# Edge time features averaged per node, fused update, top-1 expert layer

A Trainium2 kernel in raw Bass, and a series of changes to it. Each change is traced through the code, then its result is given.

The PE turns edge attributes into time features in `tf_p`, ACT moves them to a ring, and they are scattered into DRAM by the block of their node in `src`; the PE then sums sorted pieces per node into `sums` with one-hot matmuls. The DVE divides the sums by their counts into `tmean`, five groups of five blocks are transposed and copied into `combT`, and `fuse` and `up` produce the node update and router logits. DVE adds the update to `token`, picks one expert per node, and sorted tokens pass through the experts' two layers in tiles. All engines run their own programs; counting semaphores such as `mean_ready`, `mt_done`, `mt_copied`, `fu_ready`, `up_done` and `oh_used` order every hand-over of SBUF and PSUM buffers.

## The inputs

The reference program's inputs, by name, type and shape:

~~~text
x: float32 [3125, 256]
src: int32 [50000]
dst: int32 [50000]
edge_attr_32: float32 [50000, 32]
L0_gnn_W_down: float32 [64, 256]
L0_gnn_b_down: float32 [64]
L0_gnn_W_time: float32 [64, 32]
L0_gnn_b_time: float32 [64]
L0_gnn_W_fusion: float32 [64, 128]
L0_gnn_b_fusion: float32 [64]
L0_gnn_W_up: float32 [256, 64]
L0_gnn_b_up: float32 [256]
L0_ffn_router_w: float32 [32, 256]
L0_ffn_router_b: float32 [32]
L0_ffn_W1: float32 [32, 256, 64]
L0_ffn_b1: float32 [32, 64]
L0_ffn_W2: float32 [32, 64, 256]
L0_ffn_b2: float32 [32, 256]
~~~

## The kernel

This version passes the check below. Parts that the changes do not touch are left out, as marked.

~~~python
from contextlib import ExitStack
import numpy as np
import concourse.bass as bass
from concourse import mybir
P = 128
NODES, CH, EDGES, ED = 3125, 256, 50000, 32
AD = 64
EXPERTS = 32
NB = -(-NODES // P)
CHUNKS, PAIRS, BATCH = 7, 4, 7
CT = PAIRS * 2 * BATCH
ET = CHUNKS * CT
GRP, GRPS = 4, 5
PIECE = GRPS * GRP
ST = PAIRS * PIECE
assert ET * P >= EDGES and ST >= CT + NB - 1 and ST <= P
ROW = AD + 2
PER_BANK, SLOT = 7, 72
BANK = 512
XT = NB + EXPERTS - 1
PRE = 5
NG = NB // PRE
PRE_HALVES = range(0, 2), range(2, PRE)
assert NB % PRE == 0
UP = AD + EXPERTS + 1
RING = 8
TROW = CH + 2
NO_NODE = NB * P - 1
assert NO_NODE >= NODES
EPS = 1e-5
f32, bf16, i32, u32 = mybir.dt.float32, mybir.dt.bfloat16, mybir.dt.int32, mybir.dt.uint32
ALU, ACT = mybir.AluOpType, mybir.ActivationFunctionType
AXX = mybir.AxisListType.X
ds = bass.ds
class Count:
    def __init__(self, eng, sem):
        self.eng, self.sem, self.n = eng, sem, 0
    def after(self, ins):
        ins.then_inc(self.sem, 1)
        self.n = self.n + 1
        self.eng.wait_ge(self.sem, self.n)
    def loop(self, i, start, stop, steps, body):
        n0 = self.n
        self.n = n0 + (i - start) * steps
        base = self.n
        body(i)
        self.n = n0 + (stop - start) * steps
def program(nc, x, src, attr_3, attr_1, wd_t, bd, wt_t, bt, wf_t, bf, wu_t, bu, wu_b, rw_t, rb, w1, b1, w2, b2, out):
    ctx = ExitStack()
    with ctx:
        def sb(name, shape, dt=f32):
            return ctx.enter_context(nc.sbuf_tensor(name, shape, dt))
        def sem(name):
            return ctx.enter_context(nc.semaphore(name))
        edges_sorted = nc.dram_tensor("edges_sorted", (CHUNKS * P * ST, ROW), f32, kind="Internal").ap()
        tokens = nc.dram_tensor("tokens", (NB * P, TROW), f32, kind="Internal").ap()
# ... lines 57 to 89 left out
        off = sb("off", [P, 1])
        attr_sb = sb("attr_sb", [3 * ED + 1, 2, 3 * P])
        ring = sb("ring", [P, 2, BATCH * ROW])
        idx_ring = sb("idx_ring", [P, 2, BATCH], u32)
# ... lines 94 to 97 left out
        bd_sb = sb("bd_sb", [AD, 1])
        wt_sb = sb("wt_sb", [3 * ED + 1, 3 * AD])
        wf_sb = sb("wf_sb", [P, AD])
        bf_sb = sb("bf_sb", [AD, 1])
        wu_sb = sb("wu_sb", [UP, CH + 2 * EXPERTS])
        wub_sb = sb("wub_sb", [P, 2, UP])
        rw_sb = sb("rw_sb", [P, 2, EXPERTS])
        rwc = wd_sb[:, :, AD:AD + EXPERTS]
        rb_sb = sb("rb_sb", [P, EXPERTS])
        b1_sb = sb("b1_sb", [P, EXPERTS * AD])
        w1_sb = sb("w1_sb", [P, EXPERTS * 2 * AD])
        w2_sb = sb("w2_sb", [AD + 1, EXPERTS * CH])
        token = sb("token", [P, NB, TROW])
        xs = token[:, :, 0:CH]
        nrm = sb("nrm", [P, PRE, CH])
        tmean = sb("tmean", [P, NB * AD])
        combT = sb("combT", [P, NB * P])
        mean5 = sb("mean5", [P, PRE, 2 * AD])
        stats = sb("stats", [P, PRE, 6])
        mv5 = sb("mv5", [P, PRE, 2])
        mv = sb("mv", [P, NB, 2])
        rstd = sb("rstd", [P, NB])
        gain = sb("gain", [P, NB])
        rcount = sb("rcount", [P, NB])
        xT = sb("xT", [P, 3, 2 * P])
        lgT_all = sb("lgT_all", [P, NB * P])
        lgT = lgT_all[0:AD + EXPERTS, :]
        fT = sb("fT", [UP, PRE * P])
        hT = sb("hT", [AD + 1, 2 * P])
        parts = sb("parts", [P, NB, 2 * EXPERTS])
        logits_sb = parts[:, :, EXPERTS:2 * EXPERTS]
        top = sb("top", [P, NB])
        from_last = sb("from_last", [P, EXPERTS])
        hid = sb("hid", [P, 2, AD])
        tok_in = sb("tok_in", [P, RING, TROW])
        place_oh = combT[:, 0:NB * P // 2].bitcast(bf16)
        tok_res = combT[:, 0:RING * CH].rearrange("p (r c) -> p r c", r=RING)
        lefts = lgT_all[:, 0:NB * XT].bitcast(bf16).rearrange("p (b k t) -> p b k t", b=NB, k=2)
        perm = sb("perm", [P, XT], u32)
        perm_f = sb("perm_f", [P, XT])
        sums = ctx.enter_context(nc.psum_tensor("sums", [P, 4 * BANK], f32))
        tfp = ctx.enter_context(nc.psum_tensor("tfp", [P, 2 * BANK], f32))
        trp = ctx.enter_context(nc.psum_tensor("trp", [P, BANK], f32))
        mmp = ctx.enter_context(nc.psum_tensor("mmp", [P, BANK], f32))
        banks = [sums[:, k * BANK:(k + 1) * BANK] for k in range(4)]
        tf_p = [tfp[:, h * BANK:(h + 1) * BANK] for h in range(2)]
        HALF = PRE * P // 2
        fused_p = [mmp[0:AD, 0:HALF], trp[0:AD, 0:HALF]]
# ... lines 146 to 148 left out
        nf_p = banks[0][0:AD + EXPERTS, 0:P]
        tok_p = [b[:, 0:2 * P] for b in tf_p]
        hid_p = [b[:, 0:AD] for b in (mmp, trp)]
        hT_p = [b[0:AD, 0:P] for b in banks[2:4]]
# ... lines 153 to 186 left out
        def settled(eng):
            eng.sem_inc(passed[eng.engine], 1)
        passed = {eng.engine: sem(f"passed_{name}") for name, eng in
                  (("dve", nc.vector), ("pool", nc.gpsimd), ("pe", nc.tensor))}
        def expert_steps(eng, step, group=None, after=3):
            def steps(t, n=RING):
                for r in range(n):
                    if r % 4 == 0:
                        values = (group(t + r),) if group else ()
                    step(t + r, r, *values)
            steps(0)
            steps(RING)
            with eng.Fori(2, XT // RING) as m:
                steps(m * RING)
            steps(XT, after)
        LATE = 4 + 4 * 3
        block = ctx.enter_context(nc.Block())
        @block.sync
        def _(sp):
            sp.dma_start(src_i[:, :], src.rearrange("(p t) -> p t", p=P)).then_inc(src_in, 16)
            def clear(c, i):
                dst = edges_sorted[:, :].rearrange("(c p j) f -> c p (j f)", c=CHUNKS, p=P)
                sp.dma_start(dst[ds(c, 1), :, i * PIECE * ROW:(i + 1) * PIECE * ROW].rearrange("o p n -> (o p) n"),
                             empty_row[:, :]).then_inc(cleared, 16)
            def attributes(q, first=False):
                for h in range(2):
                    if not first:
                        sp.wait_ge(tf_done[h], q)
                    sp.dma_start(attr_sb[0:3 * ED, h, 0:2 * P], attr_3[:, ds((2 * q + h) * 2 * P, 2 * P)]).then_inc(attr_in[h], 16)
                    sp.dma_start(attr_sb[0:ED, h, 2 * P:3 * P], attr_1[:, ds((2 * q + h) * P, P)]).then_inc(attr_in[h], 16)
            def load_piece(c, i):
                if i == 0:
                    for h in range(2):
                        sp.wait_ge(scattered[h], BATCH * 16 * PAIRS * (c + 1))
                sp.wait_ge(oh_used[-1], 1 + PAIRS * c + i)
                sp.dma_start(edges_sb[:, i % 2, :], edges_sorted[:, :].rearrange("(c p j) f -> c p (j f)", c=CHUNKS, p=P)
                             [ds(c, 1), :, i * PIECE * ROW:(i + 1) * PIECE * ROW].rearrange("o p n -> (o p) n")
                             ).then_inc(edges_in[i % 2], 16)
# ... lines 225 to 229 left out
            for k in range(3):
                sp.dma_start(wt_sb[k * ED:(k + 1) * ED, k * AD:(k + 1) * AD], wt_t).then_inc(gw_in, 16)
                sp.dma_start(wt_sb[3 * ED:3 * ED + 1, k * AD:(k + 1) * AD], bt).then_inc(gw_in, 16)
            sp.dma_start(bt_sb[:, :], bt).then_inc(gw_in, 16)
            sp.dma_start(xs[:, :, :], x.rearrange("(b p) c -> p b c", p=P)).then_inc(x_in, 16)
# ... lines 235 to 253 left out
            sp.dma_start(b1_sb[:, :], b1.to_broadcast([P, EXPERTS * AD])).then_inc(late_in, 16)
            def stage(s, ahead=None, first=False, last=False):
                for i in range(PAIRS):
                    if i == PAIRS - 1 and not last or i < PAIRS - 1 and not first:
                        attributes(PAIRS * s + i + 1)
                    if ahead:
                        ahead(s, i)
                    if i == 0:
                        load_piece(s - 1, 0)
                        load_piece(s - 1, 1)
                    elif i < PAIRS - 1:
                        load_piece(s - 1, i + 1)
            def clear_next(s, i):
                if i == 0:
                    sp.wait_ge(cleared, 16 * PAIRS * (s + 2))
                clear(s + 2, i)
# ... lines 270 to 285 left out
            with sp.Fori(0, NG) as g:
                sp.wait_ge(tok_built, 2 * (g + 1))
                sp.wait_ge(x1_ready, 1 + PRE * (g + 1))
                sp.dma_start(tokens[ds(g * (PRE * P), PRE * P), :].rearrange("(b p) c -> p b c", p=P),
                             token[:, ds(g * PRE, PRE), :]).then_inc(tok_out, 16)
        @block.gpsimd
        def _(pool):
# ... lines 293 to 299 left out
            pool.iota(part_i[:, :], pattern=[[1, 1]], base=0, channel_multiplier=1).then_inc(consts, 1)
            pool.memset(ident[:, :], 0.0).then_inc(pool_step, 1)
            pool.memset(before[:, :], 0.0).then_inc(pool_step, 1)
            pool.wait_ge(pool_step, 4)
# ... lines 304 to 318 left out
            pool.wait_ge(perm_ready, 1)
            pool.wait_ge(tok_out, 16 * NG)
            def gather(t):
                pool.indirect_dma_start(tok_in[:, t % RING, :], None, tokens[:, :],
                                        bass.IndirectOffsetOnAxis(ap=perm[:, t:t + 1], axis=0)).then_inc(tok_loaded[t % RING], 16)
# ... lines 324 to 335 left out
        def _(act):
            def batches(q, first=False, between=lambda h: None):
                for h in range(2):
                    act.wait_ge(tf_done[h], q + 1)
# ... lines 340 to 342 left out
                    act.activation(r[:, :, 0:AD], tfp[:, h * BANK:h * BANK + BATCH * AD].rearrange("p (j f) -> p j f", f=AD),
                                   ACT.Relu).then_inc(ring_ready[h], 1)
                    act.activation(r[:, :, ROW - 1], lo[:, ds((2 * q + h) * BATCH, BATCH)], ACT.Copy).then_inc(ring_ready[h], 1)
                    act.activation(idx_ring[:, h, :], rows_i[:, ds((2 * q + h) * BATCH, BATCH)], ACT.Copy
                                   ).then_inc(ring_ready[h], 1)
                    between(h)
            def stdev(ready, blocks):
                act.wait_ge(var_ready, ready)
                act.activation(rstd[:, blocks], mv[:, blocks, 1], ACT.Sqrt, bias=epsb[:, 0:1]).then_inc(std_ready, 1)
            def stdev_x1(g):
                stdev(NG + g + 1, ds(g * PRE, PRE))
            act.wait_ge(ones_set, 1)
            act.wait_ge(rows_ready, 1)
            def prepare_group(g):
                def norm(r):
                    act.wait_ge(tr_done, 1 + g * PRE + r + 1)
                    act.activation(xT[:, r % 3, :], trp[:, 0:2 * P], ACT.Copy).then_inc(tr_copied, 1)
                def features(r):
                    b = g * PRE + r
                    act.wait_ge(nf_done, b + 1)
                    act.activation(combT[0:AD, ds(b * P, P)], nf_p[0:AD, :], ACT.Relu, bias=bd_sb[:, 0:1]).then_inc(nf_ready, 1)
                    act.activation(lgT[AD:AD + EXPERTS, ds(b * P, P)], nf_p[AD:AD + EXPERTS, :], ACT.Copy).then_inc(lg_kept, 1)
                def half(h):
                    if h == 0:
                        norm(0)
                    for r in PRE_HALVES[h]:
                        if r + 1 < PRE:
                            norm(r + 1)
                        features(r)
                return half
            batches(0, first=True)
            batches(1)
            stdev(NG, slice(0, NB))
            act.wait_ge(mw_in, 16 * 6)
            with act.Fori(2, PAIRS) as i:
                batches(i, between=prepare_group(i - 2))
            act.wait_ge(rows_ready, 2)
            batches(PAIRS, between=prepare_group(2))
            batches(PAIRS + 1, between=prepare_group(3))
            batches(PAIRS + 2, between=prepare_group(4))
            batches(PAIRS + 3)
            act.wait_ge(rows_ready, 3)
            batches(2 * PAIRS)
            with act.Fori(2, CHUNKS - 1) as s:
                with act.Fori(0, PAIRS - 1) as i:
                    batches(PAIRS * s + i + 1)
                act.wait_ge(rows_ready, s + 2)
                batches(PAIRS * (s + 1))
            with act.Fori(PAIRS * (CHUNKS - 1) + 1, PAIRS * CHUNKS) as q:
                batches(q)
            act.wait_ge(late_in, 16 * LATE)
            act.wait_ge(lg_kept, 1 + NB)
            def means_transposed(g):
                act.wait_ge(mt_done, 1 + g + 1)
                act.activation(combT[AD:P, ds(g * PRE * P, 4 * P)], tf_p[0][AD:P, :], ACT.Copy).then_inc(mt_copied, 1)
                act.activation(combT[AD:P, ds((g * PRE + 4) * P, P)], tf_p[1][AD:P, 0:P], ACT.Copy).then_inc(mt_copied, 1)
            def fused(g):
                act.wait_ge(fu_done, g + 1)
                act.wait_ge(up_done, 1 + PRE * g)
                act.activation(fT[AD:AD + EXPERTS, :], lgT[AD:AD + EXPERTS, ds(g * (PRE * P), PRE * P)], ACT.Copy).then_inc(fu_ready, 1)
                for k, half in enumerate(fused_p):
                    act.activation(fT[0:AD, k * HALF:(k + 1) * HALF], half, ACT.Relu, bias=bf_sb[:, 0:1]).then_inc(fu_ready, 1)
            means_transposed(0)
            fused(0)
            means_transposed(1)
            with act.Fori(1, NG - 1) as g:
                fused(g)
                means_transposed(g + 1)
                stdev_x1(g - 1)
            fused(NG - 1)
            stdev_x1(NG - 2)
            stdev_x1(NG - 1)
            def step(t, r):
                h = r % 2
                if not (isinstance(t, int) and t >= XT):
                    act.wait_ge(tok_tr, t + 1)
                    if not (isinstance(t, int) and t < 2):
                        act.wait_ge(hid_done, t - 1)
                    act.activation(xT[:, h, :], tok_p[h], ACT.Copy).then_inc(tok_trc, 1)
                j = t - 2
                if not (isinstance(t, int) and (j < 0 or j >= XT)):
                    act.wait_ge(ht_done, j + 1)
                    if not (isinstance(t, int) and j < 2):
                        act.wait_ge(o_done, j - 1)
                    act.activation(hT[0:AD, h * P:(h + 1) * P], hT_p[h], ACT.Relu).then_inc(ht_ready, 1)
            expert_steps(act, step)
        @block.vector
        def _(dve):
            st = Count(dve, dve_step)
            V = nc.vector
            dve.wait_ge(consts, 3)
            V.memset(wt_sb[:, :], 0.0).then_inc(wt_zero, 1)
            V.memset(wu_sb[:, :], 0.0).then_inc(wu_zero, 1)
            V.memset(ones[:, :], 1.0).then_inc(dve_step, 1)
            V.memset(attr_sb[3 * ED:3 * ED + 1, :, :], 1.0).then_inc(dve_step, 1)
            V.memset(ring[:, :, :].rearrange("p h (j f) -> p h j f", f=ROW)[:, :, :, AD], 1.0).then_inc(dve_step, 1)
            V.memset(hT[AD:AD + 1, :], 1.0).then_inc(dve_step, 1)
            V.memset(epsb[:, :], EPS).then_inc(dve_step, 1)
            V.memset(cend[:, 0:1], 0.0).then_inc(dve_step, 1)
            V.memset(slot_w[:, :], float(SLOT)).then_inc(dve_step, 1)
            V.tensor_copy(iota[:, :], iota_i[:, :]).then_inc(dve_step, 1)
            V.tensor_copy(part[:, :], part_i[:, :]).then_inc(dve_step, 1)
            st.n = 9
            dve.wait_ge(dve_step, st.n)
            V.memset(slot_w[:, PER_BANK - 1:NB:PER_BANK], float(BANK - (PER_BANK - 1) * SLOT)).then_inc(ones_set, 1)
            dve.wait_ge(ones_set, 1)
            V.memset(mean5[:, :, :], 0.0).then_inc(ones_set, 1)
            V.memset(fT[UP - 1:UP, :], 1.0).then_inc(ones_set, 1)
            V.tensor_scalar(blocks_left[:, :], iota[:, 0:NB], -1.0, float(NB - 1), ALU.mult, ALU.add).then_inc(ones_set, 1)
            V.tensor_scalar(parts_left[:, :], part[:, :], -1.0, float(P - 1), ALU.mult, ALU.add).then_inc(ones_set, 1)
            V.tensor_scalar(from_last[:, :], iota[:, 0:EXPERTS], -1.0, float(EXPERTS), ALU.mult, ALU.add).then_inc(ones_set, 1)
            dve.wait_ge(src_in, 16)
            st.after(V.tensor_scalar(tmp_i[:, :], src_i[:, :], 7, None, ALU.logical_shift_right))
            st.after(V.tensor_copy(blk[:, :], tmp_i[:, :]))
            st.after(V.tensor_scalar(tmp_i[:, :], src_i[:, :], P - 1, None, ALU.bitwise_and))
            st.after(V.tensor_copy(lo[:, :], tmp_i[:, :]))
            flat = lambda a: a.rearrange("p b t -> p (b t)")
            def ranking(key, n, w, c, row_of, weight, last, table_out):
                oh = flat(onehot[:, :, :])[:, 0:w * n].rearrange("p (b t) -> p b t", t=n)
                cu = flat(cum[:, :, :])[:, 0:w * n].rearrange("p (b t) -> p b t", t=n)
                def count():
                    st.after(V.tensor_tensor(oh, key.rearrange("p (o t) -> p o t", o=1).to_broadcast([P, w, n]),
                                             iota[:, 0:w].rearrange("p (b o) -> p b o", o=1).to_broadcast([P, w, n]),
                                             ALU.is_equal))
                    st.after(V.tensor_tensor_scan(flat(cu), ones[:, 0:1].to_broadcast([P, w * n]), flat(oh), 0.0,
                                                  ALU.mult, ALU.add))
                    st.after(V.tensor_copy(cend[:, 1:w + 1], cu[:, :, n - 1]))
                    V.tensor_tensor(cnt[:, 0:w], cend[:, 1:w + 1], cend[:, 0:w], ALU.subtract).then_inc(cnt_ready, 1)
                def place():
# ... lines 472 to 475 left out
                    st.after(V.tensor_tensor_scan(tend[:, 0:w], ones[:, 0:1].to_broadcast([P, w]), nt[:, 0:w], 0.0,
                                                  ALU.mult, ALU.add))
                    st.after(V.tensor_tensor(base[:, 0:w], tend[:, 0:w], nt[:, 0:w], ALU.subtract))
                    st.after(V.scalar_tensor_tensor(base[:, 0:w], base[:, 0:w], float(P), before_p[:, 0:w], ALU.mult, ALU.add))
                    st.after(V.scalar_tensor_tensor(base[:, 0:w], base[:, 0:w], -1.0, cend[:, 0:w], ALU.add, ALU.subtract))
                    st.after(V.tensor_scalar(le[:, 0:w], tend[:, 0:w], part[:, 0:1], None, ALU.is_le))
                    st.after(V.tensor_tensor(le[:, 0:w], le[:, 0:w], weight, ALU.mult))
                    V.reduce_sum(off[:, :], le[:, 0:w], axis=AXX).then_inc(off_ready, 1)
                    st.after(V.tensor_tensor(cu, cu, base[:, 0:w].rearrange("p (b o) -> p b o", o=1).to_broadcast([P, w, n]),
# ... lines 485 to 488 left out
                def tabulate():
                    dve.wait_ge(off_row, c + 1)
                    V.tensor_scalar(table_out, table_p, last, None, ALU.min).then_inc(table_ready, 1)
                return count, place, tabulate
            def rank_edges(c):
                def rows():
                    st.after(V.tensor_copy(pos_i[:, :], pos[:, 0:CT]))
                    st.after(V.tensor_scalar(pos_h[:, :], pos_i[:, :], 7, None, ALU.logical_shift_right))
                    st.after(V.tensor_scalar(pos_l[:, :], pos_i[:, :], P - 1, None, ALU.bitwise_and))
                    st.after(V.tensor_scalar(pos_l[:, :], pos_l[:, :], float(ST), None, ALU.mult))
                    st.after(V.tensor_tensor(pos[:, 0:CT], pos_l[:, :], pos_h[:, :], ALU.add))
                    V.tensor_tensor(rows_i[:, ds(c * CT, CT)], pos[:, 0:CT], chunk_base[:, ds(c, 1)].to_broadcast([P, CT]),
                                    ALU.add).then_inc(rows_ready, 1)
# ... lines 502 to 511 left out
            for k in range(2):
                V.scalar_tensor_tensor(rwc[:, k, :], rw_sum, -1.0 / CH, rw_sb[:, k, :], ALU.mult, ALU.add).then_inc(rwc_ready, 1)
            dve.wait_ge(x_in, 16)
            def block_stats(b, r):
                settled(dve)
                V.bn_stats(stats[:, r, :], xs[:, ds(b, 1), :].rearrange("p o c -> p (o c)")).then_inc(dve_step, 1)
            def group_stats(g):
                st.n = st.n + PRE
                dve.wait_ge(dve_step, st.n)
                settled(dve)
                for r in range(PRE):
                    V.bn_aggr(mv5[:, r, :], stats[:, r, :]).then_inc(dve_step, 1)
                st.n = st.n + PRE
                dve.wait_ge(dve_step, st.n)
                V.tensor_copy(mv[:, ds(PRE * g, PRE), :], mv5[:, :, :]).then_inc(var_ready, 1)
            with dve.Fori(0, NG) as g:
                def all_stats(g):
                    for r in range(PRE):
                        block_stats(PRE * g + r, r)
                    group_stats(g)
# ... lines 532 to 538 left out
            V.tensor_copy(wu_sb[AD:AD + EXPERTS, CH + EXPERTS:CH + 2 * EXPERTS], ident[AD:AD + EXPERTS, AD:AD + EXPERTS]
                          ).then_inc(wur_ready, 1)
            def normed(to, b, ready):
                xb = xs[:, ds(b, 1), :].rearrange("p o c -> p (o c)")
                V.tensor_scalar(to, xb, mv[:, ds(b, 1), 0], rstd[:, ds(b, 1)], ALU.subtract, ALU.mult).then_inc(ready, 1)
                return xb
            with dve.Fori(0, NG) as g:
                def norm(g):
                    dve.wait_ge(tr_done, 1 + PRE * g)
                    for r in range(PRE):
                        normed(nrm[:, r, :], PRE * g + r, xn_ready)
                    dve.wait_ge(xn_ready, PRE * g + PRE)
                    group = xs[:, ds(PRE * g, PRE), :]
                    st.after(V.tensor_tensor(group, group, nrm[:, :, :], ALU.add))
# ... lines 553 to 555 left out
            def node_onehots(c, i):
                n = PAIRS * c + i
                dve.wait_ge(edges_in[i % 2], 16 * (PAIRS // 2 * c + i // 2 + 1))
                for r in range(GRPS):
                    dve.wait_ge(oh_used[r], 2 + n)
                    rows = edges_sb[:, i % 2, r * GRP * ROW:(r + 1) * GRP * ROW].rearrange("p (j f) -> p j f", f=ROW)
                    V.tensor_tensor(node_oh[:, r, :].rearrange("p (j n) -> p j n", n=P),
                                    rows[:, :, ROW - 1:ROW].to_broadcast([P, GRP, P]),
                                    iota[:, :].rearrange("p (o n) -> p o n", o=1).to_broadcast([P, GRP, P]),
                                    ALU.is_equal).then_inc(oh_ready[r], 1)
            with dve.Fori(1, CHUNKS - 2) as s:
                def mid(s):
                    parts = rank_edges(s + 2)
                    for i in range(PAIRS):
                        node_onehots(s - 1, i)
                        if i < len(parts):
                            parts[i]()
                st.loop(s, 1, CHUNKS - 2, steps, mid)
            for c in range(CHUNKS - 3, CHUNKS):
                for i in range(PAIRS):
                    node_onehots(c, i)
            for r in range(GRPS):
                dve.wait_ge(oh_used[r], 2 + PAIRS * CHUNKS)
            dve.wait_ge(nf_ready, 1 + NB)
            for k in range(4):
                a, z = k * PER_BANK, min(NB, (k + 1) * PER_BANK)
                sl = slots[:, k, 0:(z - a) * SLOT].rearrange("p (b f) -> p b f", f=SLOT)
                st.after(V.tensor_scalar(rcount[:, a:z], sl[:, :, AD], 1.0, None, ALU.max))
            st.after(V.reciprocal(rcount[:, :], rcount[:, :]))
            for k in range(4):
                a, z = k * PER_BANK, min(NB, (k + 1) * PER_BANK)
                sl = slots[:, k, 0:(z - a) * SLOT].rearrange("p (b f) -> p b f", f=SLOT)
                st.after(V.tensor_tensor(tmean[:, a * AD:z * AD].rearrange("p (b f) -> p b f", f=AD), sl[:, :, 0:AD],
                                         rcount[:, a:z].rearrange("p (b o) -> p b o", o=1).to_broadcast([P, z - a, AD]),
                                         ALU.mult))
            def means(g):
                dve.wait_ge(mt_done, 1 + g)
                V.tensor_copy(mean5[:, :, AD:2 * AD], tmean[:, ds(g * PRE * AD, PRE * AD)].rearrange("p (b f) -> p b f", f=AD)
                              ).then_inc(mean_ready, 1)
            def add_group(g):
                for r in range(PRE):
                    b = PRE * g + r
                    xb = xs[:, ds(b, 1), :].rearrange("p o c -> p (o c)")
                    dve.wait_ge(up_done, 1 + b + 1)
                    lg = parts[:, ds(b, 1), :].rearrange("p o e -> p (o e)")
                    V.tensor_tensor(xb, xb, up_p[r][:, 0:CH], ALU.add).then_inc(x1_ready, 1)
                    V.tensor_copy(lg, up_p[r][:, CH:CH + 2 * EXPERTS]).then_inc(lg_ready, 1)
                    dve.wait_ge(x1_ready, 1 + b + 1)
                    block_stats(b, r)
                group_stats(g)
            def route_group(g):
                blocks = ds(PRE * g, PRE)
                lg = parts[:, blocks, EXPERTS:2 * EXPERTS]
                by_block = lambda a: a[:, blocks].rearrange("p (b o) -> p b o", o=1).to_broadcast([P, PRE, EXPERTS])
                by_expert = lambda a: a[:, :].rearrange("p (o e) -> p o e", o=1).to_broadcast([P, PRE, EXPERTS])
                dve.wait_ge(std_ready, 1 + g + 1)
                st.after(V.reciprocal(rstd[:, blocks], rstd[:, blocks]))
                V.tensor_copy(token[:, blocks, CH:CH + 1], mv[:, blocks, 0:1]).then_inc(tok_built, 1)
                V.tensor_copy(token[:, blocks, CH + 1:CH + 2], rstd[:, blocks].rearrange("p (b o) -> p b o", o=1)
                              ).then_inc(tok_built, 1)
                dve.wait_ge(lg_ready, 1 + PRE * (g + 1))
                st.after(V.tensor_tensor(lg, lg, by_block(gain), ALU.mult))
                st.after(V.tensor_tensor(lg, lg, parts[:, blocks, 0:EXPERTS], ALU.add))
                st.after(V.tensor_tensor(lg, lg, by_block(rstd), ALU.mult))
                st.after(V.tensor_tensor(lg, lg, by_expert(rb_sb), ALU.add))
                settled(dve)
                st.after(V.reduce_max(top[:, blocks], lg, axis=AXX))
                st.after(V.tensor_tensor(lg, lg, by_block(top), ALU.is_equal))
                st.after(V.tensor_tensor(lg, lg, by_expert(from_last), ALU.mult))
                settled(dve)
                st.after(V.reduce_max(top[:, blocks], lg, axis=AXX))
                st.after(V.tensor_scalar(blk[:, blocks], top[:, blocks], -1.0, float(EXPERTS), ALU.mult, ALU.add))
            ROUTE_STEPS = 10
            means(0)
            means(1)
            add_group(0)
            with dve.Fori(1, NG - 1) as g:
                def step(g):
                    means(g + 1)
                    add_group(g)
                    route_group(g - 1)
                st.loop(g, 1, NG - 1, 2 * PRE + ROUTE_STEPS, step)
            route_group(NG - 2)
            add_group(NG - 1)
            route_group(NG - 1)
            def tokens_of_tiles():
                st.after(V.tensor_copy(pos_i[:, 0:NB], pos[:, 0:NB]))
                st.after(V.tensor_scalar(pos_h[:, 0:NB], pos_i[:, 0:NB], 7, None, ALU.logical_shift_right))
                st.after(V.tensor_scalar(pos_l[:, 0:NB], pos_i[:, 0:NB], P - 1, None, ALU.bitwise_and))
                in_tile = lambda a: a[:, 0:NB].rearrange("p (b o) -> p b o", o=1)
                first, second = lefts[:, :, 0, :], lefts[:, :, 1, :]
                st.after(V.tensor_tensor(first, in_tile(pos_h).to_broadcast([P, NB, XT]),
                                         iota[:, 0:XT].rearrange("p (o t) -> p o t", o=1).to_broadcast([P, NB, XT]), ALU.is_equal))
                V.tensor_scalar(second, first, parts_left[:, 0:1], None, ALU.mult).then_inc(oh_built, 1)
                dve.wait_ge(oh_built, 1)
                V.tensor_tensor(first, first, in_tile(blocks_left).to_broadcast([P, NB, XT]), ALU.mult).then_inc(oh_built, 1)
                for g in range(NG):
                    a = g * PRE
                    V.tensor_tensor(place_oh[:, a * P:(a + PRE) * P].rearrange("p (b j) -> p b j", j=P),
# ... lines 655 to 660 left out
            dve.wait_ge(perm_summed, 1)
            st.after(V.tensor_scalar(perm_f[:, :], perm_p[:, 0:XT], -float(P), float(NO_NODE), ALU.mult, ALU.add))
            V.tensor_tensor(perm[:, :], perm_f[:, :], perm_p[:, XT:2 * XT], ALU.subtract).then_inc(perm_ready, 1)
            dve.wait_ge(late_in, 16 * LATE)
# ... lines 665 to 675 left out
            def step(t, r, expert):
                fixed = isinstance(t, int)
                if not (fixed and t >= XT):
                    dve.wait_ge(tok_loaded[r], 2 * (t - r) + 16)
                    if not (fixed and t < 4):
                        dve.wait_ge(tok_tr, t - 3)
                    V.tensor_scalar(nrm[:, r % 4, :], tok_in[:, r, 0:CH], tok_in[:, r, CH:CH + 1], tok_in[:, r, CH + 1:CH + 2],
                                    ALU.subtract, ALU.mult).then_inc(tok_normed, 1)
                j = t - 2
                if not (fixed and (j < 0 or j >= XT)):
                    dve.wait_ge(hid_done, j + 1)
                    if not (fixed and j < 2):
                        dve.wait_ge(ht_done, j - 1)
                    V.tensor_tensor(hid[:, r % 2, :], hid_p[r % 2], b1_sb[:, ds(expert[r % 4 - 2] * AD, AD)], ALU.add
                                    ).then_inc(hid_ready, 1)
                j, r = t - 4, (r - 4) % RING
                if not (fixed and (j < 0 or j >= XT)):
                    dve.wait_ge(o_done, j + 1)
                    if not (fixed and j < RING):
                        dve.wait_ge(stored[r], 2 * (j - r))
                    V.scalar_tensor_tensor(tok_res[:, r, 0:CH], res_p[r % 2], 0.0, tok_in[:, r, 0:CH], ALU.max, ALU.add
                                           ).then_inc(o_ready, 1)
            expert_steps(dve, step, tile_expert, 4)
        @block.tensor
        def _(pe):
            T = nc.tensor
            def rank_sums(c, w):
                pe.wait_ge(cnt_ready, c + 1)
                T.matmul(before_p[:, 0:w], before[:, :], cnt[:, 0:w], start=True, stop=True)
                T.matmul(total_p[:, 0:w], ones[:, :], cnt[:, 0:w], start=True, stop=True).then_inc(cnt_sum, 1)
            def rank_row(c):
                pe.wait_ge(off_ready, c + 1)
                T.matmul(table_p, off[:, 0:1], ident[:, :], start=True, stop=True).then_inc(off_row, 1)
            def time_features(q, between=lambda h: None):
                for h in range(2):
# ... lines 711 to 720 left out
            def reduce_piece(c, i):
                pe.wait_ge(edges_in[i % 2], 16 * (PAIRS // 2 * c + i // 2 + 1))
                for r in range(GRPS):
                    t0 = i * PIECE + r * GRP
                    _, place = nc.values_load_multi_w_load_instructions(
                        table[0:1, ds(c, 1), t0:t0 + GRP].rearrange("a o t -> a (o t)"), engines=[mybir.EngineType.PE],
                        min_val=0, max_val=3 * BANK + 4 * SLOT,
                        skip_runtime_bounds_check_because="a sum of slot widths up to the spare slot")
                    pe.wait_ge(oh_ready[r], c * PAIRS + i + 1)
                    for j in range(GRP):
                        a = (r * GRP + j) * ROW
                        last = T.matmul(sums[:, ds(place[j], AD + 1)], node_oh[:, r, j * P:(j + 1) * P],
                                        edges_sb[:, i % 2, a:a + AD + 1], start=False, stop=True, skip_group_check=True)
                    last.then_inc(oh_used[r], 1)
            pe.wait_ge(consts, 5)
            pe.wait_ge(ones_set, 1)
            pe.wait_ge(gw_in, 16 * 7)
            rank_sums(0, NB)
# ... lines 739 to 745 left out
                def transposed(r):
                    b = g * PRE + r
                    pe.wait_ge(xn_ready, b + 1)
                    pe.wait_ge(tr_copied, 1 + b)
                    for k in range(2):
                        last = T.transpose(trp[:, k * P:(k + 1) * P], nrm[:, r, k * P:(k + 1) * P], ident[:, :])
                    last.then_inc(tr_done, 1)
                def features(r):
                    b = g * PRE + r
                    pe.wait_ge(tr_copied, 1 + b + 1)
                    pe.wait_ge(nf_ready, 1 + b)
                    pe.wait_ge(lg_kept, 1 + b)
                    for k in range(2):
                        last = T.matmul(nf_p, wd_sb[:, k, :], xT[:, r % 3, k * P:(k + 1) * P], start=(k == 0), stop=(k == 1))
                    last.then_inc(nf_done, 1)
                def half(h):
                    if h == 0:
                        transposed(0)
                    for r in PRE_HALVES[h]:
                        if r + 1 < PRE:
                            transposed(r + 1)
                        features(r)
# ... lines 768 to 775 left out
            last.then_inc(wur_done, 1)
            with pe.Fori(0, PRE - 1) as g:
                time_features(g + 3, between=prepare_group(g))
            last_group = prepare_group(PRE - 1)
# ... lines 780 to 787 left out
            for k in range(4):
                T.matmul(slots[:, k, :], zrow[:, 0:P], zrow[:, :], start=True, stop=True)
            def stage(s, ranks=True, ahead=0, last=False):
                for i in range(PAIRS):
                    if i >= ahead and not (last and i == PAIRS - 1):
                        time_features(s * PAIRS + i + 1)
                    if i == 0:
                        pe.wait_ge(table_ready, s)
                    if i == 2 and ranks:
                        rank_row(s + 2)
                    reduce_piece(s - 1, i)
                    if i == 0 and ranks:
                        rank_sums(s + 2, NB)
            stage(1, ahead=3)
            with pe.Fori(2, CHUNKS - 2) as s:
                stage(s)
            stage(CHUNKS - 2, ranks=False)
            stage(CHUNKS - 1, ranks=False, last=True)
            pe.wait_ge(table_ready, CHUNKS)
            for i in range(PAIRS):
                reduce_piece(CHUNKS - 1, i)
            pe.wait_ge(late_in, 16 * LATE)
            def mean_rows(g):
                pe.wait_ge(mean_ready, g + 1)
                for r in range(PRE):
                    to = tf_p[r // 4][:, r % 4 * P:(r % 4 + 1) * P]
                    last = T.transpose(to, mean5[:, r, :], ident[:, :])
                last.then_inc(mt_done, 1)
            def fuse(g):
                pe.wait_ge(mt_copied, 2 * g + 2)
                pe.wait_ge(fu_ready, 1 + 3 * g)
                for k in range(2):
                    last = T.matmul(fused_p[k], wf_sb[:, :], combT[:, ds(g * (PRE * P) + k * HALF, HALF)], start=True, stop=True)
                last.then_inc(fu_done, 1)
            def up(g):
                pe.wait_ge(fu_ready, 1 + 3 * g + 3)
                for r in range(PRE):
                    if r in (0, 4):
                        pe.wait_ge(x1_ready, 1 + PRE * g + r // 4)
                        pe.wait_ge(lg_ready, 1 + PRE * g + r // 4)
                    T.matmul(up_p[r], fT[:, r * P:(r + 1) * P], wu_sb[:, :], start=True, stop=True).then_inc(up_done, 1)
            mean_rows(0)
            with pe.Fori(0, NG - 1) as g:
                fuse(g)
                mean_rows(g + 1)
                up(g)
            fuse(NG - 1)
            up(NG - 1)
            pe.wait_ge(x1_ready, 1 + NB)
            pe.wait_ge(lg_ready, 1 + NB)
            rank_sums(CHUNKS, EXPERTS)
            rank_row(CHUNKS)
            for b in range(NB):
                if b % PRE == 0:
                    pe.wait_ge(oh_built, 2 + b // PRE + 1)
                last = T.matmul(perm_p, place_oh[:, b * P:(b + 1) * P], lefts[:, b, :, :].rearrange("p k t -> p (k t)"),
                                start=(b == 0), stop=(b == NB - 1))
            last.then_inc(perm_summed, 1)
            pe.wait_ge(perm_ready, 1)
            pe.wait_ge(table_ready, CHUNKS + 1)
            def tile_experts(t):
                fixed = isinstance(t, int)
                first = max(0, t - 3) if fixed else t - 3
                n = min(6, XT - first) if fixed and t >= XT else 6
                _, e = nc.values_load_multi_w_load_instructions(
                    table[0:1, CHUNKS, ds(first, n)], engines=[mybir.EngineType.PE], min_val=0, max_val=EXPERTS - 1,
                    skip_runtime_bounds_check_because="clamped to the last expert")
                lead = t - first if fixed else 3
                return {k - lead: v for k, v in enumerate(e)}
            def step(t, r, expert):
                fixed = isinstance(t, int)
                h, o = r % 2, (r + 1) % 2
                if not (fixed and t >= XT):
                    pe.wait_ge(tok_normed, t + 1)
                    if not (fixed and t < 2):
                        pe.wait_ge(tok_trc, t - 1)
                    for k in range(2):
                        last = T.transpose(tok_p[h][:, k * P:(k + 1) * P], nrm[:, r % 4, k * P:(k + 1) * P], ident[:, :])
                    last.then_inc(tok_tr, 1)
                j = t - 1
                if not (fixed and (j < 0 or j >= XT)):
                    e = expert[r % 4 - 1]
                    pe.wait_ge(tok_trc, j + 1)
                    if not (fixed and j < 2):
                        pe.wait_ge(hid_ready, j - 1)
                    for k in range(2):
                        last = T.matmul(hid_p[o], xT[:, o, k * P:(k + 1) * P], w1_sb[:, ds(e * (2 * AD) + k * AD, AD)],
                                 start=(k == 0), stop=(k == 1))
                    last.then_inc(hid_done, 1)
                j = t - 2
                if not (fixed and (j < 0 or j >= XT)):
                    pe.wait_ge(hid_ready, j + 1)
                    if not (fixed and j < 2):
                        pe.wait_ge(ht_ready, j - 1)
                    settled(pe)
                    T.transpose(hT_p[h], hid[:, h, :], ident[:, :]).then_inc(ht_done, 1)
                j = t - 3
                if not (fixed and (j < 0 or j >= XT)):
                    e = expert[r % 4 - 3]
                    pe.wait_ge(ht_ready, j + 1)
                    if not (fixed and j < 2):
                        pe.wait_ge(o_ready, j - 1)
                    T.matmul(res_p[o], hT[:, o * P:(o + 1) * P], w2_sb[:, ds(e * CH, CH)], start=True, stop=True
                             ).then_inc(o_done, 1)
            expert_steps(pe, step, tile_experts)
_ARGS = ["x", "src", "attr_3", "attr_1", "wd_t", "bd", "wt_t", "bt", "wf_t", "bf", "wu_t", "bu", "wu_b", "rw_t", "rb", "w1", "b1", "w2", "b2"]
def kernel(**inputs):
# ... lines 895 to 923 left out
    for name in _ARGS:
        maps[f"{name}_dram"] = arrays[name]
        aps.append(nc.dram_tensor(f"{name}_dram", arrays[name].shape, mybir.dt.from_np(arrays[name].dtype),
                                  kind="ExternalInput").ap())
    out = nc.dram_tensor("out_dram", (NODES, CH), f32, kind="ExternalOutput").ap()
# ... lines 929 to 932 left out
~~~

## The check

Each version is built for the chip and then run in the instruction-level simulator with its race detector on. The run must end, and the outputs must be finite and agree with the reference within bounds. A version can fail by a data race (a PSUM bank conflict among them), a semaphore race, a deadlock, NaN or inf, wrong values, a read of memory that it has not written, or a refusal by the build. The simulator fills memory that was never written with NaN and refuses most reads of bytes that still belong to an earlier tile.

## Change 1, to the kernel above

~~~diff
--- before.py
+++ after.py
@@ -112,7 +112,6 @@
         nrm = sb("nrm", [P, PRE, CH])
         tmean = sb("tmean", [P, NB * AD])
         combT = sb("combT", [P, NB * P])
-        mean5 = sb("mean5", [P, PRE, 2 * AD])
         stats = sb("stats", [P, PRE, 6])
         mv5 = sb("mv5", [P, PRE, 2])
         mv = sb("mv", [P, NB, 2])
@@ -394,8 +393,8 @@
             act.wait_ge(lg_kept, 1 + NB)
             def means_transposed(g):
                 act.wait_ge(mt_done, 1 + g + 1)
-                act.activation(combT[AD:P, ds(g * PRE * P, 4 * P)], tf_p[0][AD:P, :], ACT.Copy).then_inc(mt_copied, 1)
-                act.activation(combT[AD:P, ds((g * PRE + 4) * P, P)], tf_p[1][AD:P, 0:P], ACT.Copy).then_inc(mt_copied, 1)
+                act.activation(combT[AD:P, ds(g * PRE * P, 4 * P)], tf_p[0][0:AD, :], ACT.Copy).then_inc(mt_copied, 1)
+                act.activation(combT[AD:P, ds((g * PRE + 4) * P, P)], tf_p[1][0:AD, 0:P], ACT.Copy).then_inc(mt_copied, 1)
             def fused(g):
                 act.wait_ge(fu_done, g + 1)
                 act.wait_ge(up_done, 1 + PRE * g)
@@ -446,7 +445,6 @@
             dve.wait_ge(dve_step, st.n)
             V.memset(slot_w[:, PER_BANK - 1:NB:PER_BANK], float(BANK - (PER_BANK - 1) * SLOT)).then_inc(ones_set, 1)
             dve.wait_ge(ones_set, 1)
-            V.memset(mean5[:, :, :], 0.0).then_inc(ones_set, 1)
             V.memset(fT[UP - 1:UP, :], 1.0).then_inc(ones_set, 1)
             V.tensor_scalar(blocks_left[:, :], iota[:, 0:NB], -1.0, float(NB - 1), ALU.mult, ALU.add).then_inc(ones_set, 1)
             V.tensor_scalar(parts_left[:, :], part[:, :], -1.0, float(P - 1), ALU.mult, ALU.add).then_inc(ones_set, 1)
@@ -585,13 +583,9 @@
             for k in range(4):
                 a, z = k * PER_BANK, min(NB, (k + 1) * PER_BANK)
                 sl = slots[:, k, 0:(z - a) * SLOT].rearrange("p (b f) -> p b f", f=SLOT)
-                st.after(V.tensor_tensor(tmean[:, a * AD:z * AD].rearrange("p (b f) -> p b f", f=AD), sl[:, :, 0:AD],
+                V.tensor_tensor(tmean[:, a * AD:z * AD].rearrange("p (b f) -> p b f", f=AD), sl[:, :, 0:AD],
                                          rcount[:, a:z].rearrange("p (b o) -> p b o", o=1).to_broadcast([P, z - a, AD]),
-                                         ALU.mult))
-            def means(g):
-                dve.wait_ge(mt_done, 1 + g)
-                V.tensor_copy(mean5[:, :, AD:2 * AD], tmean[:, ds(g * PRE * AD, PRE * AD)].rearrange("p (b f) -> p b f", f=AD)
-                              ).then_inc(mean_ready, 1)
+                                         ALU.mult).then_inc(mean_ready, 1)
             def add_group(g):
                 for r in range(PRE):
                     b = PRE * g + r
@@ -626,12 +620,9 @@
                 st.after(V.reduce_max(top[:, blocks], lg, axis=AXX))
                 st.after(V.tensor_scalar(blk[:, blocks], top[:, blocks], -1.0, float(EXPERTS), ALU.mult, ALU.add))
             ROUTE_STEPS = 10
-            means(0)
-            means(1)
             add_group(0)
             with dve.Fori(1, NG - 1) as g:
                 def step(g):
-                    means(g + 1)
                     add_group(g)
                     route_group(g - 1)
                 st.loop(g, 1, NG - 1, 2 * PRE + ROUTE_STEPS, step)
@@ -808,10 +799,13 @@
                 reduce_piece(CHUNKS - 1, i)
             pe.wait_ge(late_in, 16 * LATE)
             def mean_rows(g):
-                pe.wait_ge(mean_ready, g + 1)
+                pe.wait_ge(mean_ready, min(-(-PRE * (g + 1) // PER_BANK), 4))
+                if g:
+                    pe.wait_ge(mt_copied, 2 * g)
                 for r in range(PRE):
-                    to = tf_p[r // 4][:, r % 4 * P:(r % 4 + 1) * P]
-                    last = T.transpose(to, mean5[:, r, :], ident[:, :])
+                    to = tf_p[r // 4][0:AD, r % 4 * P:(r % 4 + 1) * P]
+                    a = (PRE * g + r) * AD
+                    last = T.transpose(to, tmean[:, a:a + AD], ident[:, :])
                 last.then_inc(mt_done, 1)
             def fuse(g):
                 pe.wait_ge(mt_copied, 2 * g + 2)
@@ -820,6 +814,7 @@
                     last = T.matmul(fused_p[k], wf_sb[:, :], combT[:, ds(g * (PRE * P) + k * HALF, HALF)], start=True, stop=True)
                 last.then_inc(fu_done, 1)
             def up(g):
+                pe.wait_ge(mean_ready, 4)
                 pe.wait_ge(fu_ready, 1 + 3 * g + 3)
                 for r in range(PRE):
                     if r in (0, 4):
@@ -827,7 +822,7 @@
                         pe.wait_ge(lg_ready, 1 + PRE * g + r // 4)
                     T.matmul(up_p[r], fT[:, r * P:(r + 1) * P], wu_sb[:, :], start=True, stop=True).then_inc(up_done, 1)
             mean_rows(0)
-            with pe.Fori(0, NG - 1) as g:
+            for g in range(NG - 1):
                 fuse(g)
                 mean_rows(g + 1)
                 up(g)
~~~

The change removes mean5 and means, transposes tmean directly into partitions 0:AD of tf_p, counts mean_ready per bank of slots, and unrolls the PE loop. Two things are to be checked: whether each mean_ready threshold in mean_rows covers all the tmean columns transposed there, and whether every DVE read of slots is finished before up writes up_p over the same PSUM.

`tmean` is filled by four `V.tensor_tensor` instructions, one per bank k of `slots`, and each adds 1 to `mean_ready`; bank k holds blocks 7k up to 7k + 6, the last one ending at block 24. The expression `min(-(-PRE * (g + 1) // PER_BANK), 4)` gives 1, 2, 3, 3, 4 for g = 0 to 4. `mean_rows(g)` reads blocks 5g to 5g + 4, so its highest blocks are 4, 9, 14, 19 and 24, in banks 0, 1, 2, 2 and 3. Each threshold is that bank number plus one. The transposes fill partitions 0:AD of `tf_p`, which `means_transposed` now reads, and `pe.wait_ge(mt_copied, 2 * g)` keeps group g behind both copies of group g - 1.

`up` opens with `pe.wait_ge(mean_ready, 4)`. That count stands only when all four reads of `slots` into `tmean` have finished, and the four earlier reads into `rcount` are each in `st.after`, so every matmul into `up_p` follows them all. The four increments precede `add_group(0)`, the DVE's first wait on matmuls of `up`, so the count is reached without help from `up`.

Verdict: it passes the check.

Result: the version passed the check.

## Change 2, on top of change 1

~~~diff
--- before.py
+++ after.py
@@ -814,7 +814,6 @@
                     last = T.matmul(fused_p[k], wf_sb[:, :], combT[:, ds(g * (PRE * P) + k * HALF, HALF)], start=True, stop=True)
                 last.then_inc(fu_done, 1)
             def up(g):
-                pe.wait_ge(mean_ready, 4)
                 pe.wait_ge(fu_ready, 1 + 3 * g + 3)
                 for r in range(PRE):
                     if r in (0, 4):
~~~

The change removes the wait for mean_ready to reach 4 at the head of up, leaving the waits in mean_rows as the only ones on that semaphore. Two things are to be checked: whether the remaining waits order all four DVE reads of slots before up(0) writes up_p, and whether mean_rows still waits for every tmean column it transposes.

Four `V.tensor_tensor` instructions read banks 0 to 3 of `slots`, each adding 1 to `mean_ready`, with no wait between them. Ahead of `up(0)` the PE waits for 1 in `mean_rows(0)` and for 2 in `mean_rows(1)`. `up(0)` then waits for `fu_ready`, which ACT raises after `mt_done` and `fu_done` from the PE. At r = 0 it asks `x1_ready` and `lg_ready` for 1, a count that stands before `add_group(0)` adds its own.

So the PE is ordered after the reads of banks 0 and 1 only. Each `up_p` output is 320 fp32 columns on 128 partitions, and the waits at `if r in (0, 4)` mark a cycle of four banks, those of `sums`, since `tf_p` and `fused_p` occupy the other four. At r = 2 the matmul writes bank 2 with no order against the third read, of blocks 14 to 20. The Trainium skill's page on PSUM states that two engines on one bank and quadrant at once collide.

The thresholds 1, 2, 3, 3, 4 in `mean_rows` still cover highest blocks 4, 9, 14, 19 and 24, so that place holds. The unordered pair on bank 2 is a data race.

Verdict: it fails with a data race.

Result: the version failed with a data race.

~~~text
PsumBankConflict: PSUM bank conflict (core 0): PE WRITE(sums) and the earlier DVE READ(sums) both use PSUM bank 2, partitions 0-31, and nothing orders them: the earlier instruction is DVE instruction #428 and engine PE is only synchronized with DVE instructions through #427. Two engines may not access one 2048-byte PSUM bank within the same 32-partition quadrant at the same time, reads included and whether or not their bytes overlap (here partitions 0-127 on DVE and 0-127 on PE): the bank is one single-ported RAM per partition and the hardware does not arbitrate. On trn2 the NEFF runs to completion and NRT reports TRAINIUM_NC_ERROR_TYPE_PSUM_COLLISION (NRT_EXEC_COMPLETED_WITH_ERR, code 1004), a colliding read can return corrupted data and a colliding Activation or DVE write is mostly dropped; measured for every pairing of a PE write, an Activation read or write and a DVE read or write in one block, clean across quadrants and across banks. Order the two with a semaphore wait, or put them on different banks. (neuron-cc's scheduler fences such pairs, in a pass concourse does not run; Tile serializes the accesses to each PSUM bank.)
[cut]
~~~

## Change 3, to the kernel above

~~~diff
--- before.py
+++ after.py
@@ -394,8 +394,8 @@
             act.wait_ge(lg_kept, 1 + NB)
             def means_transposed(g):
                 act.wait_ge(mt_done, 1 + g + 1)
-                act.activation(combT[AD:P, ds(g * PRE * P, 4 * P)], tf_p[0][AD:P, :], ACT.Copy).then_inc(mt_copied, 1)
-                act.activation(combT[AD:P, ds((g * PRE + 4) * P, P)], tf_p[1][AD:P, 0:P], ACT.Copy).then_inc(mt_copied, 1)
+                act.activation(combT[AD:P, ds(g * PRE * P, 4 * P)], tf_p[0][0:AD, :], ACT.Copy).then_inc(mt_copied, 1)
+                act.activation(combT[AD:P, ds((g * PRE + 4) * P, P)], tf_p[1][0:AD, 0:P], ACT.Copy).then_inc(mt_copied, 1)
             def fused(g):
                 act.wait_ge(fu_done, g + 1)
                 act.wait_ge(up_done, 1 + PRE * g)
~~~

The change makes means_transposed copy partitions 0:AD of tf_p, in place of AD:P, into partitions AD:P of combT. Two things are to be checked: whether partitions 0:AD of tf_p hold the transposed means that mean_rows produces from mean5, and whether an activation may read partitions starting at 0 and write partitions starting at AD.

`mean5` is [P, PRE, 2 * AD]. `V.memset(mean5[:, :, :], 0.0)` clears all of it, and `means` then writes only `mean5[:, :, AD:2 * AD]`, so columns 0:AD stay zero. `mean_rows` transposes the full 128 columns of `mean5[:, r, :]` into 128 partitions of `tf_p`, where column m becomes partition m. The means therefore lie on partitions AD:P, and partitions 0:AD hold zeros. The changed lines copy those zeros into `combT[AD:P, ...]` for all 25 blocks, under the same `mt_done` wait.

The copy itself is legal: the Trainium skill's page on SBUF gives each operand its own start address and the instruction one channel count, and here both sides span 64 partitions, one from 0 and one from 64. All the bytes read are written, so nothing is refused and no NaN arises.

`fuse` multiplies the 128 rows of `combT` by `wf_sb`. Rows 0:AD still carry the node features, but rows AD:P now add nothing, so the edge means drop out of `fT`, of the update added to `token`, and of the router logits. The outputs are finite but wrong.

Verdict: it gives wrong values.

Result: the version gave wrong values.

~~~text
output 0 (3125, 256): relative error 4.024e-01 (under 2e-2 is asked for); farthest at (1891, 90): 3.5757734775543213 for -0.5957568883895874
~~~
